# A change to a kernel

A Trainium2 kernel in Tile for eight cores. Each change is traced through the code before it is run; then its result is given, and at the end why.

## The inputs

From the reference program:

~~~python
kernel_name = 'mk_xattn_seq_d1_seqx_r4_669047'
~~~

The reference program's inputs, by name, type and shape, before any split over the cores:

~~~text
x: bfloat16 [32, 256, 320]
ctx_2048: bfloat16 [32, 120, 512]
fside_S_0: bfloat16 [256]
L0_xattn_W_q: bfloat16 [320, 320]
L0_xattn_W_k: bfloat16 [512, 320]
L0_xattn_W_v: bfloat16 [512, 320]
L0_xattn_W_k_ip: bfloat16 [512, 320]
L0_xattn_W_v_ip: bfloat16 [512, 320]
L0_xattn_W_out: bfloat16 [320, 320]
L0_xattn_b_out: bfloat16 [320]
~~~

## The kernel

This version passes the check below. Parts that the changes do not touch are left out, as marked.

~~~python
import numpy as np
import concourse.bass as bass
from concourse import mybir
from concourse.kernels.custom_comms.operand import get_peer_info
from concourse.libnrt import PhysicalAddress, logical_to_physical_core_id
AF = mybir.ActivationFunctionType
ALU = mybir.AluOpType
AX = mybir.AxisListType
BF = mybir.dt.bfloat16
F32 = mybir.dt.float32
NB, S, C, T, TX, E, H = 4, 256, 320, 120, 116, 512, 20
def input_shard_spec():
    c = ("core_a", "core_b", "hbm")
    return {"x": (c, None, None), "ctx_2048": (c, None, None)}
def _const_tables():
    p = np.arange(128)
    tab = np.zeros((128, 34), np.float32)
    for hl in range(8):
        tab[:, hl * 4 : 4 + hl * 4] = (p // 16 == hl)[:, None]
    tab[:, 32] = (p % 32) < 16
    tab[:, 33] = (p % 32) >= 16
    return tab
def kernel(tc, ins, outs):
# ... lines 24 to 29 left out
    tab_d = nc.inline_tensor(_const_tables(), name="tab")
    ET = mybir.EngineType
    LO, HI = float(2.0**-60), float(2.0**60)
    LAST = NB - 1
    with (
        tc.sbuf_pool(name="const", bufs=1) as cp,
        tc.sbuf_pool(name="pp", bufs=12) as ppool,
        tc.sbuf_pool(name="small", bufs=2) as sm,
        tc.psum_pool(name="psS", bufs=2) as psS,
        tc.psum_pool(name="psU", bufs=2) as psU,
        tc.psum_pool(name="psW", bufs=2) as psW,
    ):
        tab = cp.tile([128, 34], F32, name="tabs")
        hm = tab[:, 0:32]
        idn = cp.tile([128, 128], BF, name="idn")
        ones = cp.tile([128, 128], BF, name="ones")
        xs = cp.tile([128, 8, 384], BF, name="xs")
        ctxs = cp.tile([128, NB, E], BF, name="ctxs")
        Wq = cp.tile([128, 3, 384], BF, name="Wq")
        Wk = cp.tile([128, 4, 384], BF, name="Wk")
        Wv = cp.tile([128, 4, C], BF, name="Wv")
        Wki = cp.tile([128, 4, 384], BF, name="Wki")
        Wvi = cp.tile([128, 4, 384], BF, name="Wvi")
        Wo = cp.tile([128, 3, C], BF, name="Wo")
        Wpc = cp.tile([128, NB, C], BF, name="Wpc")
        bob = cp.tile([128, C], BF, name="bob")
        msk = cp.tile([128, 2], BF, name="msk")
        mh = cp.tile([128, 1], F32, name="mh")
        msk32 = cp.tile([128, 2], F32, name="msk32")
        xT = cp.tile([128, NB, 3, S], BF, name="xT")
        qT = cp.tile([128, NB, 3, S], BF, name="qT")
        ctxT = cp.tile([128, NB, 4, T], BF, name="ctxT")
        kE = cp.tile([128, NB, 3, TX], BF, name="kE")
        kO = cp.tile([128, NB, 3, TX], BF, name="kO")
        G = cp.tile([128, NB, T], BF, name="G")
        V = cp.tile([128, NB, H, 21], BF, name="V")
        rnip = cp.tile([128, 16], F32, name="rnip")
        ipx = cp.tile([16, E], BF, name="ipx")
        ipT = cp.tile([128, 4, 16], BF, name="ipT")
        kipb = cp.tile([128, 3, NB, 32], BF, name="kipb")
        vipb = cp.tile([128, 3, NB, 80], BF, name="vipb")
        aip = cp.tile([128, NB, 2, 80], F32, name="aip")
        comb = [cp.tile([128, 2, 512], BF, name=f"comb{i}") for i in range(2)]
        res = cp.tile([128, 8, C], BF, name="res")
        gath = cp.tile([128, NB, 7, 2 * C], BF, name="gath")
        rmx = cp.tile([128, 2, 2, H], F32, name="rmx")
        rmn = cp.tile([128, 2, 2, H], F32, name="rmn")
        good = cp.tile([128, 4 * H], BF, name="good")
        goodb = cp.tile([128, 4 * H], BF, name="goodb")
        flag = cp.tile([1, 1], F32, name="flag")
        flags = cp.tile([1, 8], F32, name="flags")
        fsum = cp.tile([1, 1], F32, name="fsum")
        fint = cp.tile([1, 1], mybir.dt.int32, name="fint")
        xsf = xs[:].rearrange("p q c -> p (q c)")[:, 0 : 8 * C]
        res2 = xsf.rearrange("p (q c) -> p q c", c=C)
        gath2 = cp.tile([128, 7, 8 * C], BF, name="gath2")
        def kview(w):
            return w[:, :].rearrange("(k p) c -> p k c", p=128)
        def load_x(b, eng):
            eng.dma_start(
                out=xs[:, 2 * b : 2 * b + 2, 0:C],
                in_=x[b].rearrange("(st p) c -> p st c", p=128),
            )
# ... lines 93 to 99 left out
        warm = cp.tile([128, 512], BF, name="warm")
# ... lines 101 to 139 left out
        for cb in comb:
# ... lines 141 to 144 left out
        def wtile(shape, dt, name):
            return psW.tile(shape, dt, name=name, tag="W")
        def utile(shape, dt, name):
            return psU.tile(shape, dt, name=name, tag="U")
        def prep_ctxT(b):
            ct = wtile([128, 4, 128], BF, "ct")
            for k in range(4):
                nc.tensor.transpose(
                    ct[:, k, 0:T], ctxs[0:T, b, k * 128 : (k + 1) * 128], idn[0:T, 0:T]
                )
            yield
            nc.scalar.copy(ctxT[:, b, :, :], ct[:, :, 0:T])
        def prep_xT(b):
            xt = wtile([128, 3, S], BF, "xt")
            for k in range(3):
                for st in range(2):
                    nc.tensor.transpose(
                        xt[:, k, st * 128 : (st + 1) * 128],
                        xs[:, 2 * b + st, k * 128 : (k + 1) * 128],
                        idn[:],
                    )
            yield
            nc.vector.tensor_copy(xT[:, b, :, :], xt[:])
        def prep_q(b, js, eng="act"):
            qp = wtile([128, 2, S], F32, "qp")
            for i, j in enumerate(js):
                for k in range(3):
                    nc.tensor.matmul(
                        qp[:, i, :],
                        lhsT=Wq[:, k, j * 128 : (j + 1) * 128],
                        rhs=xT[:, b, k, :],
                        start=k == 0,
                        stop=k == 2,
                    )
            yield
            dst = qT[:, b, js[0] : js[-1] + 1, :]
            if eng == "act":
                nc.scalar.mul(dst, qp[:, 0 : len(js), :], 0.25)
            else:
                nc.vector.tensor_scalar(dst, qp[:, 0 : len(js), :], 0.25, None, op0=ALU.mult)
        def prep_kG(b, js=(0, 1, 2), withG=True, split=False):
            kp = wtile([128, 4, 128], F32, "kp")
            n = len(js)
# ... lines 188 to 216 left out
        def prep_vc(b):
            nc.gpsimd.tensor_tensor(
                V[0:TX, b, :, 17:21],
                G[0:TX, b, TX:T].unsqueeze(1).to_broadcast([TX, H, 4]),
                rnip[0:TX, 4 * b : 4 * b + 4].unsqueeze(1).to_broadcast([TX, H, 4]),
                op=ALU.mult,
            )
            yield
        def prep_v(b):
            vp = wtile([128, 512], F32, "vp")
            for k in range(4):
                nc.tensor.matmul(
                    vp[0:TX, 0:C],
                    lhsT=ctxT[:, b, k, 0:TX],
                    rhs=Wv[:, k, :],
                    start=k == 0,
                    stop=k == 3,
                )
            yield
            nc.scalar.copy(
                V[0:TX, b, :, 0:16], vp[0:TX, 0:C].rearrange("p (h d) -> p h d", d=16)
            )
        def prep_rnip():
            junk = sm.tile([16, E], BF, name="junk", bufs=1)
            n2 = sm.tile([16, 1], F32, name="n2", bufs=1)
            nc.scalar.activation(junk[:], ipx[:], AF.Square, accum_out=n2[:])
            rn = sm.tile([16, 1], F32, name="rn", bufs=1)
            nc.vector.tensor_scalar(n2[:], n2[:], 1e-24, None, op0=ALU.max)
            nc.gpsimd.tensor_tensor(rn[:], n2[:], mh[0:16], op=ALU.pow)
            dg = sm.tile([16, 16], F32, name="dg", bufs=1)
# ... lines 247 to 249 left out
            on32 = sm.tile([16, 128], F32, name="on32", bufs=1)
# ... lines 251 to 256 left out
        def prep_ipT():
            it = wtile([128, 4, 16], BF, "it")
            for k in range(4):
                nc.tensor.transpose(
                    it[:, k, :], ipx[:, k * 128 : (k + 1) * 128], idn[0:16, 0:16]
                )
            yield
            nc.vector.tensor_copy(ipT[:], it[:])
        def prep_ip(which):
            W = (Wki, Wvi)[which]
# ... lines 267 to 277 left out
            for j in range(3):
# ... lines 279 to 295 left out
                )
        def prep_wa(b):
            wp = wtile([128, 512], F32, "wp")
            for j in range(3):
                kk = 128 if j < 2 else 64
                nc.tensor.matmul(
                    wp[0:80, 0:C],
                    lhsT=vipb[0:kk, j, b, :],
                    rhs=Wo[0:kk, j, :],
                    start=j == 0,
                    stop=j == 2,
                )
            for st in range(2):
                for j in range(3):
                    n = 32 if j < 2 else 16
                    o = C + st * 80 + j * 32
                    nc.tensor.matmul(
                        wp[:, o : o + n],
                        lhsT=qT[:, b, j, st * 128 : (st + 1) * 128],
                        rhs=kipb[:, j, b, 0:n],
                        start=True,
                        stop=True,
                    )
            yield
            nc.scalar.copy(Wpc[0:80, b, :], wp[0:80, 0:C])
            nc.scalar.copy(
                aip[:, b, :, :], wp[:, C : C + 160].rearrange("p (s f) -> p s f", s=2)
            )
        def heat(n, mk=None):
            hp = (mk or utile)([128, 512], F32, "hp")
            for _ in range(n):
                nc.tensor.matmul(
                    hp[:], lhsT=warm[:, 0:128], rhs=warm[:], start=True, stop=True
                )
        Pa, Wa, Pt, St, Sp = {}, {}, {}, {}, {}
# ... lines 331 to 345 left out
        def unit_S(b, u):
            sp = psS.tile([128, 2, 2, S], F32, name="sp", tag="S")
            if b < LAST or u == 2:
                uu = 4 if b == LAST else u
                for pr in range(2):
                    for i in range(2):
                        slot = 2 * uu + i
                        j, rg = slot // 4, 32 * (slot % 4)
                        nc.tensor.matmul(
                            sp[0:TX, i, pr, :],
                            lhsT=(kE, kO)[pr][rg : rg + 32, b, j, :],
                            rhs=qT[rg : rg + 32, b, j, :],
                            start=True,
                            stop=True,
                        )
            else:
                st, r0 = u // 3, 2 * ((u % 3) % 2)
                for jj in range(2):
                    for pr in range(2):
                        for i in range(2):
                            rg = 32 * (r0 + i)
                            nc.tensor.matmul(
                                sp[0:TX, i, jj, pr * 128 : pr * 128 + 128],
                                lhsT=(kE, kO)[pr][rg : rg + 32, b, jj, :],
                                rhs=qT[rg : rg + 32, b, jj, st * 128 : st * 128 + 128],
                                start=True,
                                stop=True,
                            )
            Sp[b, u] = sp
        def unit_exp(b, u):
            P = ppool.tile([128, 4, S], BF, name="P")
            po = P[0:TX]
            if b < LAST or u == 2:
                po = po.rearrange("p (i r) s -> p i r s", r=2)
            else:
                po = po.rearrange("p (i r) s -> p i r s", i=2)
            nc.scalar.activation(po, Sp[b, u][0:TX], AF.Exp)
            Pt[b, u] = P
            for h, st, ix in unit_heads(b, u):
                Pa[b, h, st] = P[(slice(0, TX),) + ix[1:]]
        def unit_U(b, u, heads=None):
            P = Pt[b, u]
            W = ppool.tile([128, 4, S], BF, name="W", bufs=10)
            for i in range(2):
                up = psU.tile([128, 2, S], F32, name="up", tag="U")
                nc.tensor.matmul(
                    up[0:TX],
                    lhsT=G[0:TX, b, 0:TX],
                    rhs=P[0:TX, 2 * i : 2 * i + 2, :],
                    start=True,
                    stop=True,
                )
                nc.vector.tensor_tensor(
                    W[0:TX, 2 * i : 2 * i + 2, :],
                    up[0:TX],
                    P[0:TX, 2 * i : 2 * i + 2, :],
                    op=ALU.mult,
                )
            for h, st, ix in heads or unit_heads(b, u):
                Wa[b, h, st] = W[(slice(0, TX),) + ix[1:]]
        def new_stats(b):
            for nm, sh in (("lu", [128, 2, 2, H]), ("rq", [128, 2, H]),
                           ("g", [128, 2, H, 4]), ("gm", [128, 2, H]), ("es", [128, 2, H])):
                St[b, nm] = sm.tile(sh, F32, name=nm)
        def pv_mm(b, pv, st, hs):
            for h in hs:
                nc.tensor.matmul(
                    pv[:, h * 22 : h * 22 + 21],
                    lhsT=Pa[b, h, st],
                    rhs=V[0:TX, b, h, :],
                    start=True,
                    stop=True,
                )
                nc.tensor.matmul(
                    pv[:, h * 22 + 21 : h * 22 + 22],
                    lhsT=Wa[b, h, st],
                    rhs=ones[0:TX, 0:1],
                    start=True,
                    stop=True,
                )
        def norms(b, pvv, ss, pool, later=False):
            lu, rq = St[b, "lu"], St[b, "rq"]
            rl, qm = lu[:, 0, ss, :], lu[:, 1, ss, :]
            rq = rq[:, ss, :]
            nc.vector.tensor_scalar(qm, pvv[:, :, :, 21], 1e-38, None, op0=ALU.max)
            if pool:
                nc.gpsimd.tensor_tensor(
                    rq, qm, mh[:].unsqueeze(2).to_broadcast([128, ss.stop - ss.start, H]), op=ALU.pow
                )
            else:
                nc.scalar.activation(rq, qm, AF.Ln)
                nc.scalar.activation(rq, rq, AF.Exp, scale=-0.5)
            nc.vector.reciprocal(rl, pvv[:, :, :, 16])
            def fin():
                nc.vector.scalar_tensor_tensor(
                    rq, in0=rl, scalar=1e12, in1=rq, op0=ALU.mult, op1=ALU.min
                )
            if later:
                return fin
            fin()
        def fin_pv(b, st):
            if st == 0:
                new_stats(b)
                St[b, "pvs"] = sm.tile([128, 2, 440], F32, name="pvs")
            pv = wtile([128, 512], F32, "pv")
            pv_mm(b, pv, st, range(H))
            yield
            nc.scalar.copy(St[b, "pvs"][:, st, :], pv[:, 0:440])
        def fin_st1(b, pool=False):
            norms(b, St[b, "pvs"][:].rearrange("p s (h e) -> p s h e", e=22), slice(0, 2), pool)
            check_acc(b)
            yield
        def fin_st2(b, eng):
            lu, rq, g = (St[b, nm] for nm in ("lu", "rq", "g"))
            pvv = St[b, "pvs"][:].rearrange("p s (h e) -> p s h e", e=22)
            eng.tensor_tensor(
                g[:], pvv[:, :, :, 17:21], rq[:].unsqueeze(3).to_broadcast([128, 2, H, 4]), op=ALU.mult
            )
            gf = g[:].rearrange("p s h n -> p s (h n)")
            eng.tensor_tensor(gf, gf, aip[:, b, :, :], op=ALU.add)
            for st in range(2):
                nc.gpsimd.tensor_tensor(
                    comb[b % 2][:, st, 0:C].rearrange("p (h d) -> p h d", d=16),
                    pvv[:, st, :, 0:16],
                    lu[:, 0, st, :].unsqueeze(2).to_broadcast([128, H, 16]),
                    op=ALU.mult,
                )
            yield
        def fin_ch1b(b, eng):
            g, gm = St[b, "g"], St[b, "gm"]
            nc.vector.tensor_reduce(gm[:], g[:], axis=AX.X, op=ALU.max)
            eng.tensor_tensor(
                g[:], g[:], gm[:].unsqueeze(3).to_broadcast([128, 2, H, 4]), op=ALU.subtract
            )
            yield
        def check_acc(b):
            lu = St[b, "lu"]
            nc.vector.tensor_tensor(rmx[:], rmx[:], lu[:], op=ALU.max)
            nc.vector.tensor_tensor(rmn[:], rmn[:], lu[:], op=ALU.min)
        def fin_ch1(b, eng, ss=slice(0, 2)):
            g, gm = St[b, "g"][:, ss], St[b, "gm"][:, ss]
            gf = g.rearrange("p s h n -> p s (h n)")
            eng.tensor_tensor(gf, gf, aip[:, b, ss, :], op=ALU.add)
            yield
            nc.vector.tensor_reduce(gm, g, axis=AX.X, op=ALU.max)
            eng.tensor_tensor(
                g, g, gm.unsqueeze(3).to_broadcast([128, ss.stop - ss.start, H, 4]), op=ALU.subtract
            )
        def fin_ch2(b, eng, ss=slice(0, 2), mid=None):
            n = ss.stop - ss.start
            g, es = St[b, "g"][:, ss], St[b, "es"][:, ss]
            nc.scalar.activation(g, g, AF.Exp)
            nc.vector.tensor_reduce(es, g, axis=AX.X, op=ALU.add)
            nc.vector.reciprocal(es, es)
            if mid:
                mid()
            if eng is nc.vector and n == 1:
                nc.vector.scalar_tensor_tensor(
                    comb[b % 2][:, ss, 384:464].rearrange("p s (h n) -> p s h n", n=4),
                    in0=es.unsqueeze(3).to_broadcast([128, n, H, 4]),
                    scalar=msk32[:, ss],
                    in1=g,
                    op0=ALU.mult,
                    op1=ALU.mult,
                )
                return
            eng.tensor_tensor(
                es, es, msk[:, ss].unsqueeze(2).to_broadcast([128, n, H]), op=ALU.mult
            )
            eng.tensor_tensor(
                comb[b % 2][:, ss, 384:464].rearrange("p s (h n) -> p s h n", n=4),
                g,
                es.unsqueeze(3).to_broadcast([128, n, H, 4]),
                op=ALU.mult,
            )
            yield
        def fin_tp(b, act=False):
            cb = comb[b % 2]
            tp = wtile([128, 2, 4, 128], BF, "tp")
            for st in range(2):
                for k in range(3):
                    nc.tensor.transpose(
                        tp[:, st, k, :], cb[:, st, k * 128 : (k + 1) * 128], idn[:]
                    )
                nc.tensor.transpose(tp[:, st, 3, :], cb[:, st, 384:512], idn[:])
            yield
            ts = sm.tile([128, 2, 4, 128], BF, name="ts")
            (nc.scalar.copy if act else nc.vector.tensor_copy)(ts[:], tp[:])
            St[b, "tsA"] = ts[:, :, 0:3, :]
            St[b, "tsB"] = ts[:, :, 3, :]
        def fin_tpA(b, sts=(0, 1), act=False, mk=None):
            cb = comb[b % 2]
            tp = (mk or wtile)([128, 2, 3, 128], BF, "tpA")
            for st in sts:
                for k in range(3):
                    nc.tensor.transpose(
                        tp[:, st, k, :], cb[:, st, k * 128 : (k + 1) * 128], idn[:]
                    )
            yield
            if (b, "tsA") not in St or len(sts) == 2:
                St[b, "tsA"] = sm.tile([128, 2, 3, 128], BF, name="tsA", bufs=1)
            ts = St[b, "tsA"]
            ss = slice(sts[0], sts[-1] + 1)
            (nc.scalar.copy if act else nc.vector.tensor_copy)(ts[:, ss], tp[:, ss])
        def fin_tpB(b, sts=(0, 1), act=False, mk=None):
            cb = comb[b % 2]
            tp = (mk or wtile)([128, 2, 128], BF, "tpB")
            for st in sts:
                nc.tensor.transpose(tp[0:81, st, :], cb[:, st, 384:465], idn[:])
            yield
            if (b, "tsB") not in St or len(sts) == 2:
                St[b, "tsB"] = sm.tile([128, 2, 128], BF, name="tsB", bufs=1)
            ts = St[b, "tsB"]
            ss = slice(sts[0], sts[-1] + 1)
            (nc.scalar.copy if act else nc.vector.tensor_copy)(ts[0:81, ss], tp[0:81, ss])
        def fp_res(b, st, fp):
            for k in range(3):
                n = min(128, C - k * 128)
                nc.tensor.matmul(
                    fp[:, k * 128 : k * 128 + n],
                    lhsT=xT[:, b, k, st * 128 : (st + 1) * 128],
                    rhs=idn[:, 0:n],
                    start=k == 0,
                    stop=False,
                )
        def fp_text(b, st, fp, first=False):
            for k in range(3):
                kk = 128 if k < 2 else 64
                nc.tensor.matmul(
                    fp[:, 0:C],
                    lhsT=St[b, "tsA"][0:kk, st, k, :],
                    rhs=Wo[0:kk, k, :],
                    start=first and k == 0,
                    stop=False,
                )
        def fp_ip(b, st, fp):
            nc.tensor.matmul(
                fp[:, 0:C],
                lhsT=St[b, "tsB"][0:81, st, :],
                rhs=Wpc[0:81, b, :],
                start=False,
                stop=True,
            )
        def fin_fp(b, st):
            fp = wtile([128, 512], F32, "fp")
            pool = b < LAST
            if not pool:
                fp_res(b, st, fp)
            fp_text(b, st, fp, pool)
            fp_ip(b, st, fp)
            yield
            if pool:
                fpc = sm.tile([128, C], F32, name="fpc", bufs=1)
                nc.scalar.copy(fpc[:], fp[:, 0:C])
                nc.gpsimd.tensor_tensor(
                    res[:, 2 * b + st, :], fpc[:], xs[:, 2 * b + st, 0:C], op=ALU.add
                )
            else:
                nc.scalar.copy(res[:, 2 * b + st, :], fp[:, 0:C])
        def fin_fpx(b, st):
            fp = wtile([128, 512], F32, "fp")
            fp_res(b, st, fp)
            fp_text(b, st, fp)
            fp_ip(b, st, fp)
            yield
            nc.scalar.copy(res2[:, 2 * b + st, :], fp[:, 0:C])
        groups = [list(range(8))]
        def phys_of(arm, r):
            lg = arm.logical - arm.logical % 8 + r
            ph = logical_to_physical_core_id(lg, arm.node_id_4, trn_type="TRN2")
            return PhysicalAddress.from_phys(ph, node_id=arm.node_id_4)
        def exchange(cc, sem, slots, mine, store):
            for arm in tc.SwitchCoreId([ET.Pool, ET.SP], n=128):
                rank = arm.logical % 8
                root = phys_of(arm, 0)
                if rank == 0:
                    total = 0
                    for r in range(1, 8):
                        src = phys_of(arm, r)
                        total += bin(get_peer_info(src, root).peer_dma_mask).count("1")
                    cc.wait_entry_barrier(synchronizes=[slots])
                    cc.wait_inc(sem, total, acquire=[slots])
                    store()
                else:
# ... lines 630 to 637 left out
                    )
        def send(cc, b, sts=(0, 1), sem=None):
            ss = slice(sts[0], sts[-1] + 1)
            cs = slice(sts[0] * C, (sts[-1] + 1) * C)
            mine = res[:, 2 * b + sts[0] : 2 * b + sts[-1] + 1, :]
            def store():
                ob = out.rearrange("(r b) (st p) c -> b p r st c", b=NB, p=128)[b]
                nc.sync.dma_start(out=ob[:, 0, ss], in_=mine)
                if len(sts) == 1:
                    nc.sync.dma_start(out=ob[:, 1:8, sts[0], :], in_=gath[:, b, :, cs])
                else:
                    for r in range(1, 8):
                        nc.sync.dma_start(
                            out=ob[:, r, ss],
                            in_=gath[:, b, r - 1, cs].rearrange("p (st c) -> p st c", c=C),
                        )
            exchange(
                cc,
                cc.sems[b] if sem is None else cc.sems[sem],
                gath[:, b, :, cs],
                mine.rearrange("p s c -> p (s c)"),
                store,
            )
            yield
        def check_send(cc):
            nc.vector.tensor_scalar(
                goodb[:], rmx[:].rearrange("p a s h -> p (a s h)"), HI, None, op0=ALU.is_le
            )
            nc.vector.scalar_tensor_tensor(
                good[:],
                in0=rmn[:].rearrange("p a s h -> p (a s h)"),
                scalar=LO,
                in1=goodb[:],
                op0=ALU.is_ge,
                op1=ALU.mult,
            )
            cq = wtile([128, 512], F32, "cq")
            nc.tensor.matmul(
                cq[0:1, 0 : 4 * H], lhsT=ones[:, 0:1], rhs=good[:], start=True, stop=True
            )
            nc.vector.tensor_reduce(flag[:], cq[0:1, 0 : 4 * H], axis=AX.X, op=ALU.add)
            cc.remote_dma_broadcast_einops(
                flags[:], flag[:], remote_sem=cc.sems[NB], repeat="R p f -> S p (R f)"
            )
        def check_recv(cc):
            cc.wait_inc(cc.sems[NB], 16, acquire=[flags[:]])
            nc.vector.tensor_reduce(fsum[:], flags[:], axis=AX.X, op=ALU.add)
            nc.vector.tensor_copy(fint[:], fsum[:])
        def run(t):
            for _ in t:
                pass
        def exact_P(b, u):
            P = ppool.tile([128, 4, S], BF, name="P")
            for st in range(2):
                sl = slice(st * 128, (st + 1) * 128)
                sp = psS.tile([128, 2, 512], F32, name="spx", tag="S")
                for i in range(2):
                    slot = 2 * u + i
                    j, rg = slot // 4, 32 * (slot % 4)
                    for pr in range(2):
                        nc.tensor.matmul(
                            sp[:, i, pr * TX : (pr + 1) * TX],
                            lhsT=qT[rg : rg + 32, b, j, sl],
                            rhs=(kE, kO)[pr][rg : rg + 32, b, j, :],
                            start=True,
                            stop=True,
                        )
                spv = sp[:, :, 0 : 2 * TX].rearrange("p i (r t) -> p i r t", t=TX)
                nm = sm.tile([128, 2, 2], F32, name="nm")
                nc.vector.tensor_reduce(nm[:], spv, axis=AX.X, op=ALU.max)
                nc.vector.tensor_scalar(nm[:], nm[:], -1.0, None, op0=ALU.mult)
                Px = sm.tile([128, 4, TX], BF, name="Px")
                for i in range(2):
                    for r in range(2):
                        nc.scalar.activation(
                            Px[:, 2 * i + r, :], spv[:, i, r, :], AF.Exp, bias=nm[:, i, r : r + 1]
                        )
                pt = wtile([128, 4, 128], BF, "pt")
                for h in range(4):
                    nc.tensor.transpose(pt[0:TX, h, :], Px[:, h, :], idn[:])
                nc.vector.tensor_copy(P[0:TX, :, sl], pt[0:TX])
            Pt[b, u] = P
            heads = [
                (4 * u + h, st, (slice(None), h, slice(st * 128, st * 128 + 128)))
                for h in range(4)
                for st in range(2)
            ]
            for h, st, ix in heads:
                Pa[b, h, st] = P[(slice(0, TX),) + ix[1:]]
            unit_U(b, u, heads)
        def exact_path(cc):
            for b in range(NB):
                for u in range(5):
                    exact_P(b, u)
                for t in (
                    fin_pv(b, 0),
                    fin_pv(b, 1),
                    fin_st1(b, True),
                    fin_st2(b, nc.gpsimd),
                    fin_ch1b(b, nc.gpsimd),
                    fin_ch2(b, nc.gpsimd),
                    fin_tpA(b),
                    fin_tpB(b),
                    fin_fpx(b, 0),
                    fin_fpx(b, 1),
                ):
                    run(t)
            def store():
                ob = out.rearrange("(r b) (st p) c -> p r (b st) c", b=NB, p=128)
                nc.sync.dma_start(out=ob[:, 0], in_=res2)
                for r in range(1, 8):
                    nc.sync.dma_start(
                        out=ob[:, r],
                        in_=gath2[:, r - 1, :].rearrange("p (q c) -> p q c", c=C),
                    )
            exchange(
                cc,
                cc.sems[NB + 1],
                gath2[:],
                xsf,
                store,
            )
        ev, held = {}, []
        def add(t, *slots):
            for n, ph in slots:
                ev.setdefault((n, ph), []).append(t)
        def warmup(n):
            while len(held) >= 2:
                run(held.pop(0))
            heat(n, wtile)
        hot = {}
        def phase(n, ph):
            for t in ev.get((n, ph), []):
                if ph == "C":
                    if n in hot:
                        warmup(hot[n])
                    while len(held) >= 2:
                        run(held.pop(0))
                    held.append(t)
                next(t, None)
                if ph != "C" and t in held and t.gi_frame is None:
                    held.remove(t)
        def pe(t, n, *more):
            add(t, (n, "C"), (n + 1, "A"), *more)
        add(prep_rnip(), (1, "B"), (3, "C"), (4, "A"))
        pe(prep_v(0), 1)
        pe(prep_ipT(), 1)
        add(prep_vc(0), (4, "B"))
        for b in range(1, NB):
            n0 = 5 * (b - 1)
            pe(prep_ctxT(b), max(n0 - 1, 0))
            pe(prep_xT(b), n0)
            pe(prep_kG(b), n0 + 1)
            pe(prep_q(b, (0, 1)), n0 + 2)
            if b == 1:
                pe(prep_ip(0), 2)
                pe(prep_ip(1), 3)
            add(prep_vc(b), (n0 + 6, "B"))
            pe(prep_v(b), n0 + 3)
            pe(prep_q(b, (2,)), n0 + 4)
            pe(prep_wa(b - 1), n0 + 4)
        pe(prep_wa(LAST), 5 * NB - 6)
        with tc.collective(
            replica_groups=groups, shared_outs=[gath[:], gath2[:], flags[:]], sems=NB + 3
        ) as cc:
            for b in range(LAST):
                n0 = 5 * (b + 1)
                fast = b == LAST - 1
                eng = nc.gpsimd
                pe(fin_pv(b, 0), n0)
                m = n0 + (0 if fast else 1)
                pe(fin_pv(b, 1), m)
                add(fin_st1(b), (m + 1, "B"))
                if fast:
                    add(fin_st2(b, nc.vector), (m + 2, "B"))
                    add(fin_ch1b(b, nc.vector), (m + 2, "B"))
                    add(fin_ch2(b, nc.gpsimd), (m + 3, "A"))
                    t = fin_tp(b, True)
                    add(t, (m + 3, "C"), (m + 4, "A"))
                    pe(fin_fp(b, 0), m + 4)
                else:
                    add(fin_st2(b, eng), (m + 2, "A"))
                    m += 3
                    add(fin_ch1b(b, eng), (m, "B"))
                    m += 1
                    add(fin_ch2(b, eng), (m, "B"))
                    m += 1
                    pe(fin_tp(b), m)
                    pe(fin_fp(b, 0), m + 1)
                    m += 1 if b == LAST - 2 else 2
                    pe(fin_fp(b, 1), m)
                    add(send(cc, b), (m + 1, "B"))
            with tc.manual_schedule(engines={ET.PE, ET.Activation, ET.DVE}):
                U = [(n // 5, n % 5) for n in range(5 * NB)]
                heat(7)
                run(prep_ctxT(0))
                run(prep_xT(0))
                heat(1)
                run(prep_kG(0, (0,), True, True))
                run(prep_q(0, (0,), "dve"))
                heat(1)
                unit_S(*U[0])
                unit_S(*U[1])
                unit_exp(*U[0])
                run(prep_kG(0, (1, 2), False))
                run(prep_q(0, (1, 2), "dve"))
                s0, s1 = slice(0, 1), slice(1, 2)
                def uh(u, st):
                    return [h for h, t, _ in unit_heads(LAST, u) if t == st]
                def vw(pv):
                    return pv[:, 0:440].rearrange("p (s h e) -> p s h e", s=1, e=22)
                def bc(t, n):
                    return t.unsqueeze(3).to_broadcast([128, 1, H, n])
                def cbv(ss):
                    return comb[LAST % 2][:, ss, 0:C].rearrange("p s (h d) -> p s h d", d=16)
                def ops(ss, pvv, ve, ge):
                    st = ss.start
                    sd = St[LAST, "lu"], St[LAST, "rq"][:, ss, :], St[LAST, "g"][:, ss]
                    lu, rq, g = sd
                    rl, qm = lu[:, 0, ss, :], lu[:, 1, ss, :]
                    gm, es = St[LAST, "gm"][:, ss], St[LAST, "es"][:, ss]
                    gf = g.rearrange("p s h n -> p s (h n)")
                    o = {}
                    o["qm"] = lambda: nc.vector.tensor_scalar(
                        qm, pvv[:, :, :, 21], 1e-38, None, op0=ALU.max
                    )
                    o["ln"] = lambda: nc.scalar.activation(rq, qm, AF.Ln)
                    o["rs"] = lambda: nc.scalar.activation(rq, rq, AF.Exp, scale=-0.5)
                    o["rl"] = lambda: nc.vector.reciprocal(rl, pvv[:, :, :, 16])
                    o["mn"] = lambda: nc.vector.scalar_tensor_tensor(
                        rq, in0=rl, scalar=1e12, in1=rq, op0=ALU.mult, op1=ALU.min
                    )
                    o["cv"] = lambda: ve.tensor_tensor(
                        cbv(ss), pvv[:, :, :, 0:16], bc(rl, 16), op=ALU.mult
                    )
                    o["g"] = lambda: ge.tensor_tensor(g, pvv[:, :, :, 17:21], bc(rq, 4), op=ALU.mult)
                    o["add"] = lambda: ge.tensor_tensor(gf, gf, aip[:, LAST, ss, :], op=ALU.add)
                    o["max"] = lambda: nc.vector.tensor_reduce(gm, g, axis=AX.X, op=ALU.max)
                    o["sub"] = lambda: nc.vector.tensor_tensor(g, g, bc(gm, 4), op=ALU.subtract)
                    o["exp"] = lambda: nc.scalar.activation(g, g, AF.Exp)
                    o["sum"] = lambda: nc.vector.tensor_reduce(es, g, axis=AX.X, op=ALU.add)
                    o["rec"] = lambda: nc.vector.reciprocal(es, es)
                    o["pip"] = lambda: nc.vector.scalar_tensor_tensor(
                        comb[LAST % 2][:, ss, 384:464].rearrange("p s (h n) -> p s h n", n=4),
                        in0=bc(es, 4),
                        scalar=msk32[:, st : st + 1],
                        in1=g,
                        op0=ALU.mult,
                        op1=ALU.mult,
                    )
                    def go(names):
                        for nm in names.split():
                            o[nm]()
                    return go
                pv30 = pv31 = None
                for n in range(5 * NB):
                    phase(n, "A")
                    if n == 5 * NB - 1:
                        pvs0 = sm.tile([128, 2, 440], F32, name="pvs")
                        nc.scalar.copy(pvs0[:, 0, :], pv30[:, 0:440])
                        d0 = ops(s0, vw(pvs0[:, 0, :]), nc.gpsimd, nc.gpsimd)
                        d0("qm ln rs rl mn g add cv")
                    else:
                        unit_exp(*U[n + 1])
                    unit_U(*U[n])
                    if n + 2 < 5 * NB:
                        unit_S(*U[n + 2])
                    phase(n, "B")
                    if n == 5 * NB - 2:
                        new_stats(LAST)
                        while len(held) >= 2:
                            run(held.pop(0))
                        pv30 = wtile([128, 512], F32, "pv30")
                        pv_mm(LAST, pv30, 0, range(H))
                    phase(n, "C")
                    if n == 5 * NB - 1:
                        pv31 = psS.tile([128, 2, 512], F32, name="pv31", tag="S")
                        for u in (2, 3):
                            pv_mm(LAST, pv31[:, 0, :], 1, uh(u, 1))
                fp31 = psS.tile([128, 2, 512], F32, name="fp31", tag="S")
                d1 = ops(s1, vw(pv31[:, 0, :]), nc.vector, nc.vector)
                d0("max sub exp")
                pv_mm(LAST, pv31[:, 0, :], 1, uh(4, 1))
                phase(5 * NB, "A")
                tA0 = fin_tpA(LAST, (0,), True, utile)
                next(tA0)
                fp30 = wtile([128, 512], F32, "fp30")
                fp_res(LAST, 0, fp30)
                fp_res(LAST, 1, fp31[:, 0, :])
                fp21 = fin_fp(LAST - 1, 1)
                next(fp21)
                d1("qm ln rs rl cv mn g")
                d0("sum")
                d1("add")
                d0("rec")
                d1("max")
                d0("pip")
                d1("sub")
                run(tA0)
                d1("exp")
                tA1 = fin_tpA(LAST, (1,), True, utile)
                next(tA1)
                run(tA1)
                run(fp21)
                run(send(cc, LAST - 1))
                tB0 = fin_tpB(LAST, (0,), True, utile)
                next(tB0)
                run(tB0)
                fp_text(LAST, 1, fp31[:, 0, :])
                fp_text(LAST, 0, fp30)
                fp_ip(LAST, 0, fp30)
                nc.scalar.copy(res[:, 2 * LAST, :], fp30[:, 0:C])
                run(send(cc, LAST, (0,)))
                d1("sum rec pip")
                check_acc(LAST)
                tB1 = fin_tpB(LAST, (1,), False, utile)
                next(tB1)
                run(tB1)
                fp_ip(LAST, 1, fp31[:, 0, :])
                nc.scalar.copy(res[:, 2 * LAST + 1, 0:160], fp31[:, 0, 0:160])
                nc.vector.tensor_copy(res[:, 2 * LAST + 1, 160:C], fp31[:, 0, 160:C])
                check_send(cc)
                run(send(cc, LAST, (1,), NB + 2))
            check_recv(cc)
            v = nc.values_load(fint[0:1, 0:1])
            with tc.If(v < 8 * 128 * 4 * H):
                exact_path(cc)
~~~

## The check

Each version is built for the chip and then run in the instruction-level simulator with its race detector on. The run must end, and the outputs must be finite and agree with the reference within bounds. A version can fail by a data race, a semaphore race, a deadlock, NaN or inf, wrong values, a read of memory that it has not written, or a refusal by the build. The simulator fills memory that was never written with NaN and refuses most reads of bytes that still belong to an earlier tile. Tile gives a tile its slot at its first write; tiles of one tag take their slots in the order in which the code first writes them, while other ready work may be reordered; a deadlock over slots is found when the kernel is built.

## Change 1, to the kernel above

~~~diff
--- before.py
+++ after.py
@@ -33,7 +33,7 @@
     LAST = NB - 1
     with (
         tc.sbuf_pool(name="const", bufs=1) as cp,
-        tc.sbuf_pool(name="pp", bufs=12) as ppool,
+        tc.sbuf_pool(name="pp", bufs=10) as ppool,
         tc.sbuf_pool(name="small", bufs=2) as sm,
         tc.psum_pool(name="psS", bufs=2) as psS,
         tc.psum_pool(name="psU", bufs=2) as psU,
@@ -385,7 +385,7 @@
                 Pa[b, h, st] = P[(slice(0, TX),) + ix[1:]]
         def unit_U(b, u, heads=None):
             P = Pt[b, u]
-            W = ppool.tile([128, 4, S], BF, name="W", bufs=10)
+            W = ppool.tile([128, 4, S], BF, name="W", bufs=9)
             for i in range(2):
                 up = psU.tile([128, 2, S], F32, name="up", tag="U")
                 nc.tensor.matmul(
@@ -407,17 +407,18 @@
             for nm, sh in (("lu", [128, 2, 2, H]), ("rq", [128, 2, H]),
                            ("g", [128, 2, H, 4]), ("gm", [128, 2, H]), ("es", [128, 2, H])):
                 St[b, nm] = sm.tile(sh, F32, name=nm)
-        def pv_mm(b, pv, st, hs):
+        def pv_mm(b, pv, st, hs, off=0):
             for h in hs:
+                o = h * 22 + off
                 nc.tensor.matmul(
-                    pv[:, h * 22 : h * 22 + 21],
+                    pv[:, o : o + 21],
                     lhsT=Pa[b, h, st],
                     rhs=V[0:TX, b, h, :],
                     start=True,
                     stop=True,
                 )
                 nc.tensor.matmul(
-                    pv[:, h * 22 + 21 : h * 22 + 22],
+                    pv[:, o + 21 : o + 22],
                     lhsT=Wa[b, h, st],
                     rhs=ones[0:TX, 0:1],
                     start=True,
@@ -451,6 +452,20 @@
             pv_mm(b, pv, st, range(H))
             yield
             nc.scalar.copy(St[b, "pvs"][:, st, :], pv[:, 0:440])
+        def fin_pvc(b, h0, h1, sts=(0, 1)):
+            if h0 == 0:
+                new_stats(b)
+                St[b, "pvs"] = sm.tile([128, 2, 440], F32, name="pvs")
+            nh = h1 - h0
+            pv = wtile([128, 512], F32, "pv")
+            for i, st in enumerate(sts):
+                pv_mm(b, pv, st, range(h0, h1), (i * nh - h0) * 22)
+            yield
+            ss = slice(sts[0], sts[-1] + 1)
+            nc.scalar.copy(
+                St[b, "pvs"][:, ss, h0 * 22 : h1 * 22],
+                pv[:, 0 : len(sts) * nh * 22].rearrange("p (s f) -> p s f", s=len(sts)),
+            )
         def fin_st1(b, pool=False):
             norms(b, St[b, "pvs"][:].rearrange("p s (h e) -> p s h e", e=22), slice(0, 2), pool)
             check_acc(b)
@@ -533,6 +548,15 @@
             (nc.scalar.copy if act else nc.vector.tensor_copy)(ts[:], tp[:])
             St[b, "tsA"] = ts[:, :, 0:3, :]
             St[b, "tsB"] = ts[:, :, 3, :]
+        def fin_tph(b, st, act=False, mk=None):
+            cb = comb[b % 2]
+            tp = (mk or wtile)([128, 4, 128], BF, "tph")
+            for k in range(4):
+                nc.tensor.transpose(tp[:, k, :], cb[:, st, k * 128 : (k + 1) * 128], idn[:])
+            yield
+            ts = sm.tile([128, 4, 128], BF, name="tsh")
+            (nc.scalar.copy if act else nc.vector.tensor_copy)(ts[:], tp[:])
+            St[b, "ts", st] = ts
         def fin_tpA(b, sts=(0, 1), act=False, mk=None):
             cb = comb[b % 2]
             tp = (mk or wtile)([128, 2, 3, 128], BF, "tpA")
@@ -573,7 +597,11 @@
                 kk = 128 if k < 2 else 64
                 nc.tensor.matmul(
                     fp[:, 0:C],
-                    lhsT=St[b, "tsA"][0:kk, st, k, :],
+                    lhsT=(
+                        St[b, "ts", st][0:kk, k, :]
+                        if (b, "ts", st) in St
+                        else St[b, "tsA"][0:kk, st, k, :]
+                    ),
                     rhs=Wo[0:kk, k, :],
                     start=first and k == 0,
                     stop=False,
@@ -581,14 +609,18 @@
         def fp_ip(b, st, fp):
             nc.tensor.matmul(
                 fp[:, 0:C],
-                lhsT=St[b, "tsB"][0:81, st, :],
+                lhsT=(
+                    St[b, "ts", st][0:81, 3, :]
+                    if (b, "ts", st) in St
+                    else St[b, "tsB"][0:81, st, :]
+                ),
                 rhs=Wpc[0:81, b, :],
                 start=False,
                 stop=True,
             )
         def fin_fp(b, st):
             fp = wtile([128, 512], F32, "fp")
-            pool = b < LAST
+            pool = b < LAST - 1
             if not pool:
                 fp_res(b, st, fp)
             fp_text(b, st, fp, pool)
@@ -659,7 +691,7 @@
                 store,
             )
             yield
-        def check_send(cc):
+        def check_mm():
             nc.vector.tensor_scalar(
                 goodb[:], rmx[:].rearrange("p a s h -> p (a s h)"), HI, None, op0=ALU.is_le
             )
@@ -675,6 +707,9 @@
             nc.tensor.matmul(
                 cq[0:1, 0 : 4 * H], lhsT=ones[:, 0:1], rhs=good[:], start=True, stop=True
             )
+            St["cq"] = cq
+        def check_send(cc):
+            cq = St["cq"]
             nc.vector.tensor_reduce(flag[:], cq[0:1, 0 : 4 * H], axis=AX.X, op=ALU.add)
             cc.remote_dma_broadcast_einops(
                 flags[:], flag[:], remote_sem=cc.sems[NB], repeat="R p f -> S p (R f)"
@@ -726,6 +761,9 @@
                 Pa[b, h, st] = P[(slice(0, TX),) + ix[1:]]
             unit_U(b, u, heads)
         def exact_path(cc):
+            for b in (LAST - 1, LAST):
+                for st in range(2):
+                    St.pop((b, "ts", st), None)
             for b in range(NB):
                 for u in range(5):
                     exact_P(b, u)
@@ -795,38 +833,38 @@
             add(prep_vc(b), (n0 + 6, "B"))
             pe(prep_v(b), n0 + 3)
             pe(prep_q(b, (2,)), n0 + 4)
-            pe(prep_wa(b - 1), n0 + 4)
-        pe(prep_wa(LAST), 5 * NB - 6)
+        for b, n in enumerate((7, 11, 15, 16)):
+            pe(prep_wa(b), n)
         with tc.collective(
             replica_groups=groups, shared_outs=[gath[:], gath2[:], flags[:]], sems=NB + 3
         ) as cc:
-            for b in range(LAST):
-                n0 = 5 * (b + 1)
+            pe(fin_pvc(LAST, 0, 16, (0,)), 17)
+            pe(fin_pvc(LAST, 16, 20, (0,)), 18)
+            for b, (p0, p1, q1, q2, q3, q4, q5, tp, f0, f1) in enumerate(
+                (
+                    (5, 6, (7, "B"), (8, "A"), (9, "B"), (9, "B"), (10, "B"), 11, 14, 15),
+                    (8, 10, (11, "B"), (12, "A"), (13, "B"), (13, "B"), (14, "B"), 16, 17, 17),
+                    (13, 15, (16, "B"), (17, "B"), (17, "B"), (18, "A"), None, 18, 19, 19),
+                )
+            ):
                 fast = b == LAST - 1
-                eng = nc.gpsimd
-                pe(fin_pv(b, 0), n0)
-                m = n0 + (0 if fast else 1)
-                pe(fin_pv(b, 1), m)
-                add(fin_st1(b), (m + 1, "B"))
+                eng = nc.vector if fast else nc.gpsimd
+                pe(fin_pvc(b, 0, 10), p0)
+                pe(fin_pvc(b, 10, 20), p1)
+                add(fin_st1(b), q1)
+                add(fin_st2(b, eng), q2)
+                add(fin_ch1b(b, eng), q3)
+                add(fin_ch2(b, nc.gpsimd), q4 if fast else q5)
                 if fast:
-                    add(fin_st2(b, nc.vector), (m + 2, "B"))
-                    add(fin_ch1b(b, nc.vector), (m + 2, "B"))
-                    add(fin_ch2(b, nc.gpsimd), (m + 3, "A"))
-                    t = fin_tp(b, True)
-                    add(t, (m + 3, "C"), (m + 4, "A"))
-                    pe(fin_fp(b, 0), m + 4)
+                    pe(fin_tph(b, 0, True), tp)
+                    pe(fin_tph(b, 1), tp)
+                    pe(fin_fp(b, 0), f0)
+                    pe(fin_fp(b, 1), f1)
                 else:
-                    add(fin_st2(b, eng), (m + 2, "A"))
-                    m += 3
-                    add(fin_ch1b(b, eng), (m, "B"))
-                    m += 1
-                    add(fin_ch2(b, eng), (m, "B"))
-                    m += 1
-                    pe(fin_tp(b), m)
-                    pe(fin_fp(b, 0), m + 1)
-                    m += 1 if b == LAST - 2 else 2
-                    pe(fin_fp(b, 1), m)
-                    add(send(cc, b), (m + 1, "B"))
+                    pe(fin_tp(b), tp)
+                    pe(fin_fp(b, 0), f0)
+                    pe(fin_fp(b, 1), f1)
+                    add(send(cc, b), (f1 + 1, "B"))
             with tc.manual_schedule(engines={ET.PE, ET.Activation, ET.DVE}):
                 U = [(n // 5, n % 5) for n in range(5 * NB)]
                 heat(7)
@@ -889,13 +927,11 @@
                         for nm in names.split():
                             o[nm]()
                     return go
-                pv30 = pv31 = None
+                pv31 = None
                 for n in range(5 * NB):
                     phase(n, "A")
                     if n == 5 * NB - 1:
-                        pvs0 = sm.tile([128, 2, 440], F32, name="pvs")
-                        nc.scalar.copy(pvs0[:, 0, :], pv30[:, 0:440])
-                        d0 = ops(s0, vw(pvs0[:, 0, :]), nc.gpsimd, nc.gpsimd)
+                        d0 = ops(s0, vw(St[LAST, "pvs"][:, 0, :]), nc.gpsimd, nc.gpsimd)
                         d0("qm ln rs rl mn g add cv")
                     else:
                         unit_exp(*U[n + 1])
@@ -903,59 +939,42 @@
                     if n + 2 < 5 * NB:
                         unit_S(*U[n + 2])
                     phase(n, "B")
-                    if n == 5 * NB - 2:
-                        new_stats(LAST)
-                        while len(held) >= 2:
-                            run(held.pop(0))
-                        pv30 = wtile([128, 512], F32, "pv30")
-                        pv_mm(LAST, pv30, 0, range(H))
                     phase(n, "C")
                     if n == 5 * NB - 1:
                         pv31 = psS.tile([128, 2, 512], F32, name="pv31", tag="S")
                         for u in (2, 3):
                             pv_mm(LAST, pv31[:, 0, :], 1, uh(u, 1))
-                fp31 = psS.tile([128, 2, 512], F32, name="fp31", tag="S")
                 d1 = ops(s1, vw(pv31[:, 0, :]), nc.vector, nc.vector)
                 d0("max sub exp")
+                phase(5 * NB, "A")
+                run(send(cc, LAST - 1))
                 pv_mm(LAST, pv31[:, 0, :], 1, uh(4, 1))
-                phase(5 * NB, "A")
-                tA0 = fin_tpA(LAST, (0,), True, utile)
-                next(tA0)
+                fp31 = psS.tile([128, 2, 512], F32, name="fp31", tag="S")
                 fp30 = wtile([128, 512], F32, "fp30")
+                fp_res(LAST, 1, fp31[:, 0, :])
                 fp_res(LAST, 0, fp30)
-                fp_res(LAST, 1, fp31[:, 0, :])
-                fp21 = fin_fp(LAST - 1, 1)
-                next(fp21)
-                d1("qm ln rs rl cv mn g")
-                d0("sum")
-                d1("add")
-                d0("rec")
-                d1("max")
-                d0("pip")
-                d1("sub")
-                run(tA0)
-                d1("exp")
+                d0("sum rec pip")
+                t0 = fin_tph(LAST, 0, True, utile)
+                next(t0)
+                d1("qm ln rs rl cv mn g add")
+                run(t0)
+                fp_text(LAST, 0, fp30)
+                fp_ip(LAST, 0, fp30)
+                d1("max sub exp")
                 tA1 = fin_tpA(LAST, (1,), True, utile)
                 next(tA1)
                 run(tA1)
-                run(fp21)
-                run(send(cc, LAST - 1))
-                tB0 = fin_tpB(LAST, (0,), True, utile)
-                next(tB0)
-                run(tB0)
-                fp_text(LAST, 1, fp31[:, 0, :])
-                fp_text(LAST, 0, fp30)
-                fp_ip(LAST, 0, fp30)
                 nc.scalar.copy(res[:, 2 * LAST, :], fp30[:, 0:C])
                 run(send(cc, LAST, (0,)))
+                fp_text(LAST, 1, fp31[:, 0, :])
+                check_acc(LAST)
                 d1("sum rec pip")
-                check_acc(LAST)
                 tB1 = fin_tpB(LAST, (1,), False, utile)
                 next(tB1)
                 run(tB1)
+                check_mm()
                 fp_ip(LAST, 1, fp31[:, 0, :])
-                nc.scalar.copy(res[:, 2 * LAST + 1, 0:160], fp31[:, 0, 0:160])
-                nc.vector.tensor_copy(res[:, 2 * LAST + 1, 160:C], fp31[:, 0, 160:C])
+                nc.scalar.copy(res[:, 2 * LAST + 1, :], fp31[:, 0, 0:C])
                 check_send(cc)
                 run(send(cc, LAST, (1,), NB + 2))
             check_recv(cc)
~~~

### Trace

1. The hunks in order.
   - P drops from 12 to 10 slots and W from 10 to 9 (SBUF, tags "P" and "W").
   - `pv_mm` gains a column offset.
   - `fin_pvc` is new: tag "W" PSUM, `St[b,"pvs"]`.
   - `fin_tph` is new: a [128,4,128] BF PSUM tile, SBUF tag "tsh", key `(b,"ts",st)`.
   - `fp_text` and `fp_ip` prefer that key.
   - `fin_fp` takes the PE residual for batch 2 as well.
   - `check_send` is split, with `cq` passed through `St`.
   - `exact_path` pops the new keys.
   - `prep_wa` moves to 7, 11, 15, 16.
   - A new timetable covers batches 0 to 2 and LAST st 0.
   - The tail is reordered: `pv30` goes and `fp21` is folded into the phases.

2. P slots. `unit_exp(*U[n + 1])` writes P(k) in trip k-1, and P(k) reuses the slot of P(k-10). Heads 0-9 come from units 0-2 of a batch, heads 10-19 from units 2-4, by `slot = 2 * uu + i` and two parities per slot.
   - Batch 0 is read at C of 5 and 6, batch 1 at 8 and 10, batch 2 at 13 and 15.
   - P10 (trip 9) needs P0, last read at 5C.
   - P15 (trip 14) needs P5, last read at 8C.
   - P17 (trip 16) needs P7, last read at 10C, and P19 (trip 18) needs P9, also 10C.
   
   Every last reader precedes its reuse in code order, so no cycle arises.

3. W slots. W(k) is written in trip k and reuses W(k-9). W9 needs W0 (5C), W11 needs W2 (6C), W14 needs W5 (8C), W16 to W18 need W7 to W9 (10C), and W19 needs W10 (13C). Nine slots are enough.

4. `fin_pvc` columns. With `o = h*22 + off` and `off = (i*nh - h0)*22`, head h0 of st 0 lands at 0. For 10..20, head 10 of st 1 lands at 220 and the last head ends at 440. For LAST, 16 heads fill 352 columns and 4 fill 88. The copy writes `h0 * 22 : h1 * 22`. All of it fits one 2 KiB bank. Each matmul has start=True on disjoint columns and nothing accumulates, so clearing the bank's bits does not alter finished data, as the Trainium skill states for PSUM.

5. Are LAST's Pa and Wa present at 17C? `unit_heads` is left out, but `unit_S` gives `st = u // 3`: units 15 and 16 supply 16 heads of st 0, and unit 17 supplies slots 8, 9 for both st. W15 and W16 come from trips 15 and 16, W17 from trip 17. `pe(fin_pvc(LAST, 0, 16, (0,)), 17)` and `pe(fin_pvc(LAST, 16, 20, (0,)), 18)` therefore name existing entries. `V[LAST]`: `prep_v(3)` ends at 14A and `prep_vc(3)` is at (16,"B"). `V[1]`, read at 8C, is complete at 6B; `V[2]`, read at 13C, at 11B; `V[0]`, read at 5C, at 4B.

6. Phase dependencies of `prep_wa`. `wa(0)` finishes at 8A, and `fin_st2(0)` is also at 8A. Which goes first? The list keeps insertion order, and the `prep_wa` loop precedes the collective, so `aip[0]` is written first. The same holds for `wa(1)` and `fin_st2(1)` at 12A. `wa(2)` ends by 16A against st2 at 17B; `wa(3)` at 17A against `d0` in trip 19. `qT[3]` with j=2 is ready at 15A, before 16C.

7. Batch chains.
   - Batch 0: copies 6A, 7A; st1 7B; st2 8A; ch1b 9B; ch2 10B; tp 11; fp 14, 15; send 16B.
   - Batch 1: second copy 11A; st1 11B; st2 12A; ch1b 13B; ch2 14B; tp 16; fp 17, 17; send 18B.
   - Batch 2: second copy 16A; st1 16B; st2 then ch1b at 17B; ch2 18A; tph 18C; fp 19C.
   
   comb[0] is rewritten at 17B, after its transposes at 11C. comb[1] is rewritten in trip 19, after 16C.

8. PSUM slots of tag "W" (two). At 17C three generators queue: LAST's pvc, fp(1,0), fp(1,1). Before the third starts, `while len(held) >= 2` runs the pvc copy, so the slot's reader is ahead of its next writer. At 15C (wa, pvc, fp) and 18C (pvc, tph, tph) the same line applies. At 19C only two fps are held; `phase(5 * NB, "A")` evacuates both before `fp30`. `cq` then takes fp21's freed slot.

9. Two-slot stats tiles. Batch 2's `pvs` is first written at 14A on batch 0's slot (last read no later than st2 at 8A). LAST's is written at 17C/18A on batch 1's (last read 12A). `lu`, `g`, `gm` and `es` follow the same order. The removed `pvs0` was one more `pvs`; `d0` now reads `St[LAST, "pvs"][:, 0, :]`, filled fully by the copies run in 17C/18C. `tsh` has three writers: batch 2 st 0, st 1, then LAST st 0, whose write follows the batch 2 fp matmuls of 19C on PE.

10. `fin_tph` reads columns 384:512 of comb. Columns 465:512 are not written by the finishers. `fin_tp` for batches 0 and 1 reads the same range of both buffers, and the initial fill under `for cb in comb:` is left out. No new bytes are read: comb[0] and comb[1] are the same tiles. `ts[0:81, 3, :]` equals the former `tsB` layout.

11. Keys. `fp_text(LAST, 1, ...)` finds no `(LAST,"ts",1)` and reads `tsA[..., 1]`, written by `fin_tpA(LAST, (1,))`; `tsB` likewise by tB1. In `exact_path` the pops remove batch 2's and LAST st 0's keys, so the freshly built `tsA` and `tsB` are read. Without stale keys the traced fallback is sound.

12. Accumulation of batch 2 in `fin_fp`. `fp_res` starts at k=0, which clears the bank's bits; k=1 and 2 overwrite their own columns; `fp_text(..., first=False)` adds; `fp_ip` ends the group. The residual comes from `xT`, which `prep_xT` fills. Closed.

13. Tail order. `check_acc(LAST)` needs all of `lu`: `d0` ran qm and rl for st 0, and `d1("qm ln rs rl ...")` ran st 1 before it. `pv31` is complete through `uh(4, 1)` before `d1`. `fp31` takes the slot of the last `sp`, whose exp ran in trip 18. PE waits for `d0("sum rec pip")` on DVE before `t0`, and DVE waits on nothing from PE after that except `pv31`, issued earlier. No circular wait appears.

14. Sends. `send(cc, LAST - 1)` now follows `phase(5 * NB, "A")`, where both ACT copies into `res[:, 4:6]` stand. Semaphore indices keep their order 0, 1, 2, 3, NB, NB+2. Root's Pool may sit in a wait for peers while `d0`'s Pool work queues behind it, but peers reach each send without needing root's `d0`. Part of `exchange` is left out; its arguments keep their shapes.

15. Space and operands. SBUF falls by 4 KiB for P and 2 KiB for W, and grows by 2 KiB for tsh. New operands on ACT and DVE read PSUM and write SBUF; Pool gets only SBUF operands, since `pvs` is SBUF.

16. Weighing. No fault was met. The riskiest new access is the reuse of the reduced W and P slots, closed by the pv reads at 8C, 10C and 13C coming before trips 14 to 19. The second is LAST's early PV, closed by units 15 to 17. A pass is forecast, with residual doubt over slot pressure around Pool ordering.

Verdict before the run: it passes the check (chance of passing: 88 in 100).

### Result

The version passed the check.

## Why change 1 passed

A near version read memory that it had not written, or went out of bounds:

~~~text
concourse.bass_interp.WorkerFailure: Worker process crashed during simulation: 1 (exit code 1), 2 (exit code 1), 3 (exit code 1), 4 (exit code 1), 5 (exit code 1), 6 (exit code 1), 7 (exit code 1), 8 (exit code 1)
Worker 1 raised RuntimeError: Attempt to read data for sbuf tensor aip_140 (id: 33) accessed memory that's uninitialized
(The other workers' errors are in this exception's `raised`, and on stderr.)
~~~

From that version to this one:

~~~diff
--- before.py
+++ after.py
@@ -834,5 +834,5 @@
             pe(prep_v(b), n0 + 3)
             pe(prep_q(b, (2,)), n0 + 4)
-        for b, n in enumerate((7, 12, 15, 16)):
+        for b, n in enumerate((7, 11, 15, 16)):
             pe(prep_wa(b), n)
         with tc.collective(
~~~

The change could most easily have broken at `aip`. `prep_wa(b)` is its printed writer: after its `yield` it runs `nc.scalar.copy(aip[:, b, :, :], ...)`. `fin_st2(b, eng)` reads `aip[:, b, :, :]` in its add. Tile takes dependencies from code order, so the copy must be traced before the add; that rule is the code's and Tile's.

For batch 1, `fin_st2` sits at (12, "A"). `for b, n in enumerate((7, 11, 15, 16))` puts the matmuls of `prep_wa(1)` at 11C and its resumption at (12, "A"). Both entries share one list, run in insertion order. The `prep_wa` loop stands before `with tc.collective(`, so the copy comes first. If the `held` queue ran it earlier, it is still ahead. Batch 0 depends on the same tie at 8A.

The near version had 12 in place of 11. Then `prep_wa(1)` starts at 12C, after the add at 12A, and the add reads an `aip` region not yet written. The message names `aip_140` and "uninitialized". It names neither batch nor instruction; batch 1 follows from the single differing number. Batches 2 and 3 have slack: copied by 16A and 17A, read at 17B and in trip 19.

On a chip. No chip run of this version is shown, and a pass in the simulator leaves that open.

The trace in hindsight. The forecast was right. Step 6 decided it: it asked which goes first at 8A and said the same of 12A, the phase that the near version's copy missed. Step 16 nevertheless ranked other accesses as riskiest.

Step 13 is false in the second half of one sentence: "PE waits for `d0("sum rec pip")` on DVE before `t0`, and DVE waits on nothing from PE after that except `pv31`, issued earlier". The `tensor_copy` in tB1 on DVE waits for PE's transpose of that tile, and the `tensor_reduce` in `check_send` waits for PE's matmul into `cq`. Both waits go back to earlier issued work, so no cycle follows.

Step 14 speaks of Pool sitting "in a wait for peers"; by default `cc.wait_inc` holds no engine. Step 9 first places the writes of LAST's `pvs` at "17C/18A"; nothing is written at 18A, because the `held` rule runs the two copies in 17C and 18C, as the same step says later. Steps 5, 10 and 14 touch left-out lines. The pass settles the slot doubt.

To carry over. When a hand-written phase timetable moves a producer, check for each buffer that its writing half is traced before its reader's phase, and where both fall in the same phase, check the insertion order of the list.
